# Latent multi-head attention block followed by a routed mixture-of-experts feed-forward

A Trainium2 kernel in raw Bass, and a series of changes to it. Each change is traced through the code, then its result is given.

`Plan` keeps one in-order queue per engine. Each op names the events it waits for, and `run` issues the queues once all ops have been recorded. Attention walks 32 units, one per batch of 512 tokens and group of four heads. In each unit tensor forms scores in PSUM, scalar takes `ACT.Exp` into eight `pt` slots, gpsimd sums those into `acc`, and tensor multiplies them with `v` into bank `CT`. The denominators come from a `ones` matmul over `acc` and are inverted in `rden`, and the product with `ctxT` goes through `wo`, two norms and the router. Work for neighbouring units and batches is interleaved through the `fill` list, `Ring` objects hand out PSUM banks and `pt` slots, and semaphore counts order everything across engines.

## The inputs

The reference program's inputs, by name, type and shape:

~~~text
L0_attn_x: float32 [8, 512, 512]
L0_attn_W_DKV: float32 [512, 128]
L0_attn_b_DKV: float32 [128]
L0_attn_W_DQ: float32 [512, 128]
L0_attn_b_DQ: float32 [128]
L0_attn_W_UK: float32 [128, 512]
L0_attn_b_UK: float32 [512]
L0_attn_W_UV: float32 [128, 512]
L0_attn_b_UV: float32 [512]
L0_attn_W_UQ: float32 [128, 512]
L0_attn_b_UQ: float32 [512]
L0_attn_W_KR: float32 [512, 32]
L0_attn_b_KR: float32 [32]
L0_attn_W_QR: float32 [512, 32]
L0_attn_b_QR: float32 [32]
L0_attn_W_O: float32 [512, 512]
L0_attn_b_O: float32 [512]
L0_ffn_router_weight: float32 [16, 512]
L0_ffn_e_bias: float32 [16]
L0_ffn_w_up: float32 [16, 512, 256]
L0_ffn_w_down: float32 [16, 256, 512]
L0_ffn_shared_up: float32 [512, 1024]
L0_ffn_shared_down: float32 [1024, 512]
~~~

## The kernel

This version passes the check below. Parts that the changes do not touch are left out, as marked.

~~~python
from contextlib import ExitStack
import concourse.bass as bass
from concourse import mybir
F32 = mybir.dt.float32
F32R = mybir.dt.float32r
I32 = mybir.dt.int32
ALU = mybir.AluOpType
ACT = mybir.ActivationFunctionType
AX = mybir.AxisListType
P = 128
D = 512
B = 8
S = 512
T = B * S
NT = T // P
H = 16
HD = 32
LAT = 128
E = 16
FI = 256
SI = 1024
NTILE = (2 * T - E) // P + E
NROW = NTILE * P
EPS = 1e-5
SCALE = 1.0 / (HD ** 0.5)
class Plan:
    ENGINES = ("tensor", "vector", "scalar", "gpsimd", "sync")
    def __init__(self, new_sem):
        self.new_sem = new_sem
        self.queue = {e: [] for e in self.ENGINES}
        self.sem = {e: new_sem("s_" + e) for e in self.ENGINES}
        self.count = {e: 0 for e in self.ENGINES}
        self.dma_sem = {}
        self.dma_count = {}
        self.at = {}
    def op(self, engine, fn, waits=(), done=None):
        self.queue[engine].append((fn, tuple(waits), done is not None and (self.sem[engine], 1)))
        if done is not None:
            self.count[engine] += 1
            self.at[done] = (self.sem[engine], self.count[engine])
    def dma(self, engine, sem, copies, waits=(), done=None):
        if sem not in self.dma_sem:
            self.dma_sem[sem] = self.new_sem("d_" + sem)
            self.dma_count[sem] = 0
        for n, fn in enumerate(copies):
            self.queue[engine].append((fn, tuple(waits) if n == 0 else (), (self.dma_sem[sem], 16)))
            self.dma_count[sem] += 16
        if done is not None:
            self.at[done] = (self.dma_sem[sem], self.dma_count[sem])
    def last(self, name):
        out = []
        for e in ("tensor", "vector", "scalar", "gpsimd"):
            if self.count[e]:
                self.at[f"{name} {e}"] = (self.sem[e], self.count[e])
                out.append(f"{name} {e}")
        for s, c in self.dma_count.items():
            self.at[f"{name} {s}"] = (self.dma_sem[s], c)
            out.append(f"{name} {s}")
        return out
    def run(self, engine, eng):
        reached = {}
        for fn, waits, inc in self.queue[engine]:
            for w in waits:
# ... lines 64 to 66 left out
                if reached.get(sem.name, 0) < value:
                    eng.wait_ge(sem, value)
                    reached[sem.name] = value
            ins = fn(eng)
            if inc:
                ins.then_inc(*inc)
class Ring:
    def __init__(self, n):
        self.n, self.k, self.held = n, 0, [None] * n
    def next(self, reader):
        i = self.k % self.n
        self.k += 1
        before, self.held[i] = self.held[i], reader
        return i, before
class Carve:
    def __init__(self, room):
        self.room, self.at = room, 0
    def __call__(self, shape, dtype=F32):
# ... lines 85 to 89 left out
        if dtype != F32:
            a = a.bitcast(dtype)
        if len(shape) == 3:
            a = a.rearrange("p (a b) -> p a b", b=shape[2])
        if len(shape) == 4:
            a = a.rearrange("p (a b c) -> p a b c", b=shape[2], c=shape[3])
        return a
def placer(nc, stack, tag):
    n = [0]
    def place(shape, dtype=F32):
        n[0] += 1
        return stack.enter_context(nc.sbuf_tensor(f"{tag}{n[0]}", shape, dtype))[:]
    return place
def variance(pl, tag, mv, w, waits):
    pl.op("vector", lambda e: e.tensor_scalar(w[:, 0, :], mv[:, :, 1], EPS, None, ALU.add), waits, f"{tag} ve")
def root(pl, tag, w):
    pl.op("scalar", lambda e: e.activation(w[:, 1, :], w[:, 0, :], ACT.Sqrt), [f"{tag} ve"], f"{tag} sq")
def inverse_root(pl, tag, w):
    ve, s0, r0, t, r = (w[:, i, :] for i in range(5))
    pl.op("vector", lambda e: e.reciprocal(r0, s0), [f"{tag} sq"], f"{tag} r0")
    pl.op("vector", lambda e: e.tensor_tensor(t, r0, r0, ALU.mult), [f"{tag} r0"], f"{tag} t1")
    pl.op("vector", lambda e: e.tensor_tensor(t, t, ve, ALU.mult), [f"{tag} t1"], f"{tag} t2")
    pl.op("vector", lambda e: e.tensor_scalar(t, t, -0.5, 1.5, ALU.mult, ALU.add), [f"{tag} t2"], f"{tag} t3")
    pl.op("vector", lambda e: e.tensor_tensor(r, r0, t, ALU.mult), [f"{tag} t3"], f"{tag} rstd")
def offset(pl, tag, mv, w):
    pl.op("vector", lambda e: e.scalar_tensor_tensor(out=w[:, 3, :], in0=mv[:, :, 0], scalar=-1.0, in1=w[:, 4, :],
                                                     op0=ALU.mult, op1=ALU.mult), [f"{tag} rstd"], f"{tag} off")
def nested(pl, waits, engines):
    for n in engines:
        pl.queue[n].append((lambda e: e.nop(), tuple(waits), False))
def loader(pl):
    def raw(a):
        return a.bitcast(F32) if a.dtype == F32R else a
    def load(eng, sem, pairs, done, waits=()):
        pl.dma(eng, sem, [lambda e, o=o, i=i: e.dma_start(raw(o), raw(i)) for o, i in pairs], waits, done)
    return load
def program(nc, ins, out):
    x_d = ins["L0_attn_x"].rearrange("b (t p) d -> b p t d", p=P)
    out_d = out.rearrange("b s d -> (b s) d")
    dram = lambda n, shape: nc.dram_tensor(n, shape, F32).ap()
# ... lines 130 to 134 left out
    with ExitStack() as ctx:
        pl = Plan(lambda name: ctx.enter_context(nc.semaphore(name)))
        sb = lambda n, s: ctx.enter_context(nc.sbuf_tensor(n, s, F32))
        ident = sb("ident", [P, P])
        lg = sb("lg", [P, NT, E])
        banks = [ctx.enter_context(nc.psum_tensor(f"bank{i}", [P, S], F32)) for i in range(8)]
        pl.dma("sync", "ident", [lambda e: e.dma_start(ident[:], ins["c_ident"])], done="ident")
        with ExitStack() as st:
            tail = attention(pl, ins, placer(nc, st, "a"), banks, ident, lg, x_d, x1_d, h_d, hT_d, kq_d)
        with ExitStack() as st:
            parts = feed_forward(pl, ins, placer(nc, st, "f"), banks, ident, lg, tail, out_d, h_d, hT_d, sh_d, id_d, yp_d)
        with ExitStack() as st:
            combine(pl, placer(nc, st, "c"), x1_d, yp_d, out_d, *parts)
        nested(pl, pl.last("end"), ["sync"])
        block = ctx.enter_context(nc.Block())
        @block.tensor
        def _(e):
            pl.run("tensor", e)
        @block.vector
        def _(e):
            pl.run("vector", e)
        @block.scalar
        def _(e):
            pl.run("scalar", e)
        @block.gpsimd
        def _(e):
            pl.run("gpsimd", e)
        @block.sync
        def _(e):
            pl.run("sync", e)
def attention(pl, ins, tile, banks, ident, lg, x_d, x1_d, h_d, hT_d, kq_d):
    NG = 4
    NU = B * NG
    NP = 8
    RS = 3
    xt = tile([P, 4, D])
    xnT = tile([P, 4, S])
    v = tile([P, 2, 4, D])
    KR = tile([P, 2, 4, S], F32R)
    pt = tile([P, NP, S])
    QR = tile([P, 2, 2, S], F32R)
    Kc = tile([P, RS, 4, S], F32R)
    Qc = tile([P, RS, 4, S], F32R)
    kq = tile([P, 4, S], F32R)
    acc = tile([P, 4, S])
    rden = tile([P, S])
    wdkv = tile([P, 4, LAT])
    wdq = tile([P, 4, LAT])
    wr = tile([P, 4, 2 * HD])
    wuk = tile([P, D])
    wuq = tile([P, D])
    wuv = tile([P, D])
    wo = tile([P, 4, D])
    rwT = tile([P, 4, E])
    pe = tile([2 * HD, S])
    bdkv = tile([P, 1])
    bdq = tile([P, 1])
    br = tile([2 * HD, 1])
    buk = tile([P, NG])
    buq = tile([P, NG])
    buv = tile([P, NG])
    bo = tile([P, D])
    ones = tile([P, HD])
    stats = tile([P, 4, 6])
    mv = tile([P, 4, 2])
    rw = tile([P, 5, 4])
    nstats = tile([P, 2, 4, 6])
    nmv = tile([P, 2, 4, 2])
    nrw = tile([P, 2, 5, 4])
    ckv = tile([P, S])
    cq = tile([P, S])
    krq = tile([2 * HD, S])
    krx = tile([P, 2, S], F32R)
    mx = tile([P, 4, 4])
    ctxT = tile([P, NG, S])
    yb = tile([P, 4, D])
    xb = tile([P, 4, D])
    hs = tile([P, 4, S])
    SC, MX, MS, CT = banks[0:2], banks[2:5], banks[5:7], banks[7]
    ms, mxr, scr, ptr = Ring(2), Ring(3), Ring(2), Ring(NP)
    load = loader(pl)
    col = lambda name: ins[name].rearrange("(p o) -> p o", o=1)
    w4 = lambda n: ins[n].rearrange("(k p) n -> p k n", p=P)
    for i in range(4):
        load("sync", f"x{i}", [(xt[:, i, :], x_d[0, :, i, :])], f"x 0 {i}")
    load("scalar", "w1", [
        (wdkv[:], w4("L0_attn_W_DKV")), (wdq[:], w4("L0_attn_W_DQ")),
        (wr[:, :, 0:HD], w4("L0_attn_W_KR")), (wr[:, :, HD:], w4("L0_attn_W_QR")),
        (bdkv[:], col("L0_attn_b_DKV")), (bdq[:], col("L0_attn_b_DQ")),
        (br[0:HD, :], col("L0_attn_b_KR")), (br[HD:, :], col("L0_attn_b_QR")),
        (pe[0:HD, :], ins["c_pe"]), (pe[HD:, :], ins["c_pe"])], "w1")
    load("sync", "w2", [
        (wuk[:], ins["L0_attn_W_UK"]), (wuq[:], ins["L0_attn_W_UQ"]), (wuv[:], ins["L0_attn_W_UV"]),
        (buk[:], ins["L0_attn_b_UK"]), (buq[:], ins["L0_attn_b_UQ"]),
        (buv[:], ins["L0_attn_b_UV"]), (xb[0:4, :, :], ins["c_sel"])], "w2")
    load("sync", "w3", [(bo[:], ins["L0_attn_b_O"].partition_broadcast(P)),
                        (wo[:], w4("L0_attn_W_O")), (rwT[:], w4("c_rwT"))], "w3")
    pl.op("gpsimd", lambda e: e.memset(ones[:], 1.0), done="ones")
    for z in range(2):
        pl.op("vector", lambda e, z=z: e.tensor_copy(KR[64:68, z, :, :], xb[0:4, :, :]), ["w2"], f"KR sel {z}")
    def front_load(b):
        if b < B:
            load("sync", "x", [(xt[:], x_d[b])], f"x {b}", [f"xT {b - 1}"])
    def front_norm(b):
        t = f"n{b}"
        def stat(half):
            for i in (2 * half, 2 * half + 1):
                pl.op("vector", lambda e, i=i: e.bn_stats(stats[:, i, :], xt[:, i, :]), [f"x {b} {i}" if b == 0 else f"x {b}"],
                      f"{t} st{i}")
            for i in (2 * half, 2 * half + 1):
                pl.op("vector", lambda e, i=i: e.bn_aggr(mv[:, i, :], stats[:, i, :]), [f"{t} st{i}"], f"{t} mv{i}")
            if half:
                variance(pl, t, mv, rw, [f"{t} mv{i}" for i in range(4)])
        def apply(half):
            if half == 0:
                inverse_root(pl, t, rw)
                offset(pl, t, mv, rw)
            for i in (2 * half, 2 * half + 1):
                pl.op("scalar", lambda e, i=i: e.activation(xt[:, i, :], xt[:, i, :], ACT.Identity, bias=rw[:, 3, i:i + 1],
                                                            scale=rw[:, 4, i:i + 1]), [f"{t} off"], f"xn {b} {i}")
        return [lambda: stat(0), lambda: stat(1), lambda: root(pl, t, rw), lambda: apply(0), lambda: apply(1)]
    def front_transpose(b, k):
        ev = f"xnT {b} {k}"
        m, free = ms.next(ev)
        for i in range(4):
            pl.op("tensor", lambda e, i=i: e.transpose(MS[m][:, i * P:(i + 1) * P], xt[:, i, k * P:(k + 1) * P], ident[:]),
                  [free, f"xn {b} {i}", "ident"], f"xTp {b} {k}" if i == 3 else None)
        if k == 3:
            pl.at[f"xT {b}"] = pl.at[f"xTp {b} 3"]
        pl.op("scalar", lambda e: e.copy(xnT[:, k, :], MS[m][:]), [f"xTp {b} {k}", b and f"r {b - 1}" or None], ev)
    def front_proj(b, what):
        w, bias, dst = {"kv": (wdkv, bdkv, ckv), "q": (wdq, bdq, cq), "r": (wr, br, krq)}[what]
        n = 2 * HD if what == "r" else LAT
        ev = f"c{what} {b}"
        m, free = ms.next(ev)
        for k in range(4):
            pl.op("tensor", lambda e, k=k: e.matmul(MS[m][0:n, :], w[:, k, :], xnT[:, k, :], start=k == 0, stop=k == 3),
                  [free, f"xnT {b} {k}", "w1"], f"{what} {b}" if k == 3 else None)
        if what != "r":
            old = [f"U {NG * b - 1} mm", f"v {b - 1} mm"] if b else []
            pl.op("scalar", lambda e: e.activation(dst[:], MS[m][:], ACT.Identity, bias=bias[:]), [f"{what} {b}"] + old, ev)
            return
        pl.op("vector", lambda e: e.scalar_tensor_tensor(out=krq[:], in0=MS[m][0:n, :], scalar=bias[:], in1=pe[:],
                                                         op0=ALU.add, op1=ALU.mult),
              [f"r {b}", "w1", b and f"krl {b - 1}" or None], ev)
        z = b % 2
        used = [f"stack {NG * (b - 2) + 3}", f"KR {b - 2}"] if b >= 2 else []
        pl.op("vector", lambda e: e.tensor_copy(krx[0:64, z, :], krq[:]), [ev] + used, f"krh {b}")
        pl.op("vector", lambda e: e.tensor_tensor(krx[64:128, z, :], krq[:], krx[0:64, z, :], ALU.subtract),
              [f"krh {b}"], f"krl {b}")
        rep = lambda r, k: krx[r:r + HD, z, :].unsqueeze(1).broadcast_to([HD, k, S])
        load("sync", f"KR{z}", [(KR[0:HD, z, :, :], rep(0, 4)), (KR[HD:2 * HD, z, :, :], rep(64, 4)),
                                (QR[0:HD, z, :, :], rep(96, 2)), (QR[HD:2 * HD, z, :, :], rep(32, 2))], f"KR {b}",
             [f"krl {b}"] + ([f"sc {NG * (b - 2) + 3} 3 3"] if b >= 2 else []))
    def front_v(b, i):
        ev = f"v {b} {i}"
        m, free = ms.next(ev)
        mm = f"v {b} mm" if i == 3 else f"vm {b} {i}"
        pl.op("tensor", lambda e: e.matmul(MS[m][:], ckv[:, i * P:(i + 1) * P], wuv[:], start=True, stop=True),
              [free, f"ckv {b}", "w2"], mm)
        pl.op("scalar", lambda e: e.copy(v[:, b % 2, i, :], MS[m][:]),
              [mm] + ([f"pv {NG * (b - 2) + 3} 3"] if b >= 2 else []), ev)
    def stack(u):
        b, g, z = u // NG, u % NG, u % RS
        y = b % 2
        def half(n, what, w, c, bias):
            ev = f"{what}lo {u}"
            mm = f"U {u} mm" if what == "q" else f"Uk {u}"
            m, free = ms.next(ev)
            pl.op("tensor", lambda e: e.matmul(MS[m][:], w[:, g * P:(g + 1) * P], c[:], start=True, stop=True),
                  [free, f"ckv {b}", f"cq {b}", "w2"], mm)
            hi, lo = kq[:, 2 * n, :], kq[:, 2 * n + 1, :]
            pl.op("scalar", lambda e: e.activation(hi, MS[m][:], ACT.Identity, bias=bias[:, g:g + 1]),
                  [mm, u and f"kq {u - 1}" or None], f"{what}hi {u}")
            pl.op("vector", lambda e: e.scalar_tensor_tensor(
                out=lo, in0=MS[m][:], scalar=bias[:, g:g + 1], in1=hi, op0=ALU.add, op1=ALU.subtract),
                [f"{what}hi {u}"], ev)
        def send():
            free = [f"sc {u - RS} 3 3"] if u >= RS else []
            load("sync", f"kq{z}", [(kq_d[z], kq[:])], f"kq {u}", [f"klo {u}", f"qlo {u}", u >= RS and f"stack {u - RS}" or None])
            rep = lambda r: krx[r:r + HD, y, :].unsqueeze(1).broadcast_to([HD, 4, S])
            load("sync", f"st{z}", [(Kc[96:128, z, :, :], rep(0)), (Qc[96:128, z, :, :], rep(32))], f"rope {u}",
                 [f"krl {b}"] + free)
            part = lambda n: kq_d[z, :, n, :].rearrange("(j p) s -> p j s", j=4)
            load("sync", f"st{z}", [(t[HD * k:HD * k + HD, z, :, :], part(n)) for t, k, n in (
                (Kc, 0, 0), (Kc, 1, 0), (Kc, 2, 1), (Qc, 0, 2), (Qc, 1, 3), (Qc, 2, 2))], f"stack {u}", [f"kq {u}"] + free)
        return [lambda: half(0, "k", wuk, ckv, buk), lambda: half(1, "q", wuq, cq, buq), send]
    def top(u, j, i):
        z = u % RS
        m, free = mxr.next(f"mx {u} {j} {i}")
        pl.op("tensor", lambda e: e.matmul(MX[m][:], Qc[:, z, j, i * P:(i + 1) * P], Kc[:, z, j, :], start=True, stop=True),
              [free, f"stack {u}"], f"mxm {u} {j} {i}")
        pl.op("vector", lambda e: e.tensor_reduce(mx[:, i, j:j + 1], MX[m][:], AX.X, ALU.max),
              [f"mxm {u} {j} {i}", u and f"mtp {u - 1}" or None], f"mx {u} {j} {i}")
    def top_rows(u):
        b = u // NG
        m, free = ms.next(f"m {u}")
        for i in range(4):
            pl.op("tensor", lambda e, i=i: e.transpose(MS[m][0:4, i * P:(i + 1) * P], mx[:, i, :], ident[:]),
                  [free, f"mx {u} 3 3"], f"mtp {u}" if i == 3 else None)
        pl.op("scalar", lambda e: e.mul(QR[64:68, b % 2, u % 2, :], MS[m][0:4, :], -1.0),
              [f"mtp {u}", u >= 2 and f"sc {u - 2} 3 3" or None], f"m {u}")
    held = {}
    def scores(u, i, j):
        b, z = u // NG, u % RS
        m, free = scr.next(f"ex {u} {i} {j}")
        last = f"sc {u} {i} {j}"
        pl.op("tensor", lambda e: e.matmul(SC[m][:], Kc[:, z, j, i * P:(i + 1) * P], Qc[:, z, j, :], start=True, stop=False),
              [free, f"stack {u}"])
        pl.op("tensor", lambda e: e.matmul(SC[m][:], KR[0:68, b % 2, j, i * P:(i + 1) * P], QR[0:68, b % 2, u % 2, :],
                                           start=False, stop=True), [f"m {u}", f"KR {b}", "KR sel 1"], last)
        p, used = ptr.next((f"pv {u} {i}", f"ac {u} {max(i, 1)} {j}"))
        held[u, i, j] = p
        pl.op("scalar", lambda e: e.activation(pt[:, p, :], SC[m][:], ACT.Exp, scale=SCALE), [last, *(used or ())],
              f"ex {u} {i} {j}")
        if i:
            a = pt[:, held[u, 0, j], :] if i == 1 else acc[:, j, :]
            pl.op("gpsimd", lambda e: e.tensor_tensor(acc[:, j, :], a, pt[:, p, :], ALU.add),
                  [f"ex {u} {i} {j}", f"ac {u} {i - 1} {j}" if i > 1 else (u and f"den {u - 1}" or None)],
                  f"ac {u} {i} {j}")
    def values(u, i):
        b, g = u // NG, u % NG
        for j in range(4):
            h = 4 * g + j
            p = held[u, i, j]
            pl.op("tensor", lambda e, p=p, j=j, h=h: e.matmul(CT[HD * j:HD * j + HD, :], v[:, b % 2, i, h * HD:h * HD + HD],
                                                              pt[:, p, :], start=i == 0, stop=i == 3),
                  [f"ex {u} {i} {j}", f"v {b} {i}", u and f"ctxc {u - 1}" or None], f"pv {u} {i}" if j == 3 else None)
    def normalise(u):
        b, g = u // NG, u % NG
        def total():
            m, free = ms.next(f"rd {u}")
            for j in range(4):
                pl.op("tensor", lambda e, j=j: e.matmul(MS[m][HD * j:HD * j + HD, :], ones[:], acc[:, j, :], start=True, stop=True),
                      [free, f"ac {u} 3 {j}", "ones"], f"den {u}" if j == 3 else None)
            pl.op("scalar", lambda e: e.copy(rden, MS[m][:]), [f"den {u}", u and f"cx {u - 1}" or None], f"rd {u}")
        def part(n):
            cut = slice(n * P, (n + 1) * P)
            pl.op("vector", lambda e: e.reciprocal(rden[:, cut], rden[:, cut]), [f"rd {u}"], f"rden {u} {n}")
            if n == 3:
                pl.op("gpsimd", lambda e: e.tensor_tensor(ctxT[:, g, :], ctxT[:, g, :], rden, ALU.mult),
                      [f"ctxc {u}", f"rden {u} {n}"], f"cx {u}")
        return [total] + [lambda n=n: part(n) for n in range(4)]
    def keep(u):
        b, g = u // NG, u % NG
        pl.op("scalar", lambda e: e.copy(ctxT[:, g, :], CT[:]), [f"pv {u} 3", b and f"o {b - 1}" or None], f"ctxc {u}")
    def project(b, i):
        ev = f"y {b} {i}"
        m, free = ms.next(ev)
        mm = f"o {b}" if i == 3 else f"om {b} {i}"
        for g in range(NG):
            pl.op("tensor", lambda e, g=g: e.matmul(MS[m][:], ctxT[:, g, i * P:(i + 1) * P], wo[:, g, :],
                                                    start=g == 0, stop=g == 3),
                  [free, f"cx {NG * b + 3}", "w3"], mm if g == 3 else None)
        pl.op("vector", lambda e: e.tensor_tensor(yb[:, i, :], MS[m][:], bo[:], ALU.add),
              [mm, "bias"] + ([f"h2s {b - 1}", f"hTp {b - 1} 3"] if b else []), ev)
    x1v = x1_d.rearrange("(b t p) d -> b p t d", p=P, t=4)
    hv = h_d.rearrange("(b t p) d -> b p t d", p=P, t=4)
    def again(b):
        old = [f"x1s {b - 1}", f"h {b - 1} 3"] if b else ["KR sel 1"]
        load("sync", "x2", [(xb[:], x_d[b])], f"x2 {b}", old)
    def norm(b, part):
        def stat(half):
            tt = f"l{b} {part}"
            for i in (2 * half, 2 * half + 1):
                pl.op("vector", lambda e, i=i: e.bn_stats(nstats[:, part, i, :], (xb if part else yb)[:, i, :]),
                      [f"x1 {b} {i}" if part else f"y {b} {i}"], f"{tt} st{i}")
            for i in (2 * half, 2 * half + 1):
                pl.op("vector", lambda e, i=i: e.bn_aggr(nmv[:, part, i, :], nstats[:, part, i, :]), [f"{tt} st{i}"], f"{tt} mv{i}")
            if half:
                variance(pl, tt, nmv[:, part], nrw[:, part], [f"{tt} mv{i}" for i in range(4)])
        def apply(half):
            tt = f"l{b} {part}"
            if half == 0:
                inverse_root(pl, tt, nrw[:, part])
                offset(pl, tt, nmv[:, part], nrw[:, part])
            for i in (2 * half, 2 * half + 1):
                r, o = nrw[:, part, 4, i:i + 1], nrw[:, part, 3, i:i + 1]
                src = (xb if part else yb)[:, i, :]
                pl.op("scalar", lambda e, i=i, r=r, o=o, src=src: e.activation(yb[:, i, :], src, ACT.Identity, bias=o, scale=r),
                      [f"{tt} off", f"x1 {b} {i}" if part else f"l{b} 0 mv{i}"], f"h {b} {i}" if part else f"yn {b} {i}")
                if part == 0:
                    pl.op("gpsimd", lambda e, i=i: e.tensor_tensor(xb[:, i, :], yb[:, i, :], xb[:, i, :], ALU.add),
                          [f"yn {b} {i}", f"x2 {b}"], f"x1 {b} {i}")
            if half and part == 0:
                load("sync", "x1s", [(x1v[b], xb[:])], f"x1s {b}", [f"x1 {b} 3"])
            if half and part:
                load("sync", "h2s", [(hv[b], yb[:])], f"h2s {b}", [f"h {b} 3"])
        return [lambda: stat(0), lambda: stat(1), lambda: root(pl, f"l{b} {part}", nrw[:, part]), lambda: apply(0), lambda: apply(1)]
    def turn(b, k):
        ev = f"hT {b} {k}"
        m, free = ms.next(ev)
        for i in range(4):
            pl.op("tensor", lambda e, i=i: e.transpose(MS[m][:, i * P:(i + 1) * P], yb[:, i, k * P:(k + 1) * P], ident[:]),
                  [free, f"h {b} {i}"], f"hTp {b} {k}" if i == 3 else None)
        pl.op("scalar", lambda e: e.copy(hs[:, k, :], MS[m][:]),
              [f"hTp {b} {k}"] + ([f"lgm {b - 1}", f"hTs {b - 1}"] if b else []), ev)
        if k == 3:
            load("sync", "hTs", [(hT_d[b], hs[:])], f"hTs {b}", [ev])
    def route(b):
        m, free = ms.next(f"lg {b}")
        for i in range(4):
            for k in range(4):
                pl.op("tensor", lambda e, i=i, k=k: e.matmul(MS[m][:, i * E:(i + 1) * E], hs[:, k, i * P:(i + 1) * P],
                                                             rwT[:, k, :], start=k == 0, stop=k == 3),
                      [free, f"hT {b} {k}", "w3"], f"lgm {b}" if i == 3 and k == 3 else None)
        pl.op("vector", lambda e: e.tensor_copy(lg[:, 4 * b:4 * b + 4, :], MS[m][:, 0:4 * E].rearrange("p (t e) -> p t e", e=E)),
              [f"lgm {b}"], f"lg {b}")
    def after(b):
        return ([lambda i=i: project(b, i) for i in range(4)], norm(b, 0), norm(b, 1),
                [lambda k=k: turn(b, k) for k in range(4)] + [lambda: route(b)])
    def before(b):
        return ([lambda k=k: front_transpose(b, k) for k in range(4)],
                [lambda w=w: front_proj(b, w) for w in ("kv", "q", "r")], [lambda i=i: front_v(b, i) for i in range(4)])
    def mixed(a, b):
        out = []
        for i in range(max(len(a), len(b))):
            out += a[i:i + 1] + b[i:i + 1]
        return out
    for f in front_norm(0):
        f()
    for k in range(4):
        front_transpose(0, k)
    for w in ("kv", "q", "r"):
        front_proj(0, w)
    for f in stack(0) + stack(1):
        f()
    front_load(1)
    for i in range(4):
        front_v(0, i)
    m, free = ms.next("bias")
    for g in range(NG):
        pl.op("tensor", lambda e, g=g: e.matmul(MS[m][:], buv[:, g:g + 1].broadcast_to([P, P]), wo[:, g, :], start=g == 0, stop=g == 3),
              [free, "w2", "w3"], "bias mm" if g == 3 else None)
    pl.op("vector", lambda e: e.tensor_tensor(bo[:], bo[:], MS[m][:], ALU.add), ["bias mm"], "bias")
    for j in range(4):
        for i in range(4):
            top(0, j, i)
    top_rows(0)
    for f in front_norm(1):
        f()
    for u in range(NU):
        b, g = u // NG, u % NG
        if g == 0 and b:
            again(b - 1)
        if g == 2:
            front_load(b + 2)
        mine = after(b - 1)[g] if b else []
        if g < 3:
            other = before(b + 1)[g] if b + 1 < B else []
        else:
            other = front_norm(b + 2) if b + 2 < B else []
        fill = mixed(normalise(u - 1) if u else [], (stack(u + 2) if u + 2 < NU else []) + other[0:1]) + (other[1:] + mine if g == 0 else mixed(mine, other[1:]))
        tops = [(j, i) for j in range(4) for i in range(4)] if u + 1 < NU else []
        nt = nf = 0
        for step in range(16):
            i, j = divmod(step, 4)
            scores(u, i, j)
            while nt < len(tops) and nt < (step + 1) * 16 // 14:
                top(u + 1, *tops[nt])
                nt += 1
            if j == 3 and i:
                values(u, i - 1)
            if step == 1 and u:
                values(u - 1, 3)
                keep(u - 1)
            if step == 14 and tops:
                top_rows(u + 1)
            while nf < len(fill) and step and nf * 15 < len(fill) * step:
                fill[nf]()
                nf += 1
    values(NU - 1, 3)
    keep(NU - 1)
    again(B - 1)
    return normalise(NU - 1) + sum(after(B - 1), [])
def feed_forward(pl, ins, tile, banks, ident, lg, tail, out_d, h_d, hT_d, sh_d, id_d, yp_d):
    NH = 2
    FIRST = 4
    LATER = 6
    LAST = NTILE - 1
    su = tile([P, 4, SI])
    hT = tile([P, NH, 4, S])
# ... lines 517 to 535 left out
    last_scores, last_values = f"sc {4 * B - 1} 3 3", f"pv {4 * B - 1} 3"
    over = [f"lg {B - 1}", f"x1s {B - 1}", f"h2s {B - 1}", f"hTs {B - 1}"]
    slot = {}
    def fetch(b):
        if b < B:
            slot[b], used = htr.next(f"up {b} 7")
            load("sync", f"hT{slot[b]}", [(hT[:, slot[b], :, :], hT_d[b])], f"hT2 {b}",
                 [used or (f"pv {4 * B - 5} 3", last_values)[slot[b]], f"hTs {b}"])
    def shared(b, beside, take, rate=1):
        def step():
            for _ in range(rate):
                if beside:
                    beside.pop(0)()
        start = {0: [last_values, f"ac {4 * B - 1} 3 3", f"ex {4 * B - 1} 3 3", f"mx {4 * B - 1} 3 3"],
                 FIRST: [f"ed {LAST}", f"ear {LAST}", f"yo {LAST}"]}.get(b, [])
        for i in range(8):
            m, free = upr.next(f"ar {b} {i}")
            for k in range(4):
                pl.op("tensor", lambda e, m=m, i=i, k=k: e.matmul(UP[m][:], su[:, k, i * P:(i + 1) * P], hT[:, slot[b], k, :],
                                                                  start=k == 0, stop=k == 3),
                      [free, f"hT2 {b}", "su"] + start, f"up {b} {i}" if k == 3 else None)
            r, used = arr.next(f"aT {b} {i}")
            pl.op("scalar", lambda e, m=m, r=r: e.activation(ar[:, r, :], UP[m][:], ACT.Relu),
                  [f"up {b} {i}", used] + start, f"ar {b} {i}")
            pl.op("scalar", lambda e, r=r, i=i: e.activation(aT[:, i, :], ar[:, r, :], ACT.Square),
                  [f"ar {b} {i}", b and f"dn {b - 1} 3" or None], f"aT {b} {i}")
            step()
        fetch(b + NH)
# ... lines 564 to 571 left out
    def store(b, i, bank):
        r, used = sor.next(f"sos {b} {i}")
        pl.op("scalar", lambda e: e.copy(so[:, r, :], bank[:]), [f"dn {b} {i}", used], f"so {b} {i}")
        load("sync", f"sos{r}", [(shv[4 * b + i], so[:, r, :])], f"sos {b} {i}", [f"so {b} {i}"])
# ... lines 576 to 585 left out
    def prepare():
        load("sync", "wdn", [(wdn[:, e_, :, :], w_in("L0_ffn_w_down", e_)) for e_ in range(LATER)], "wdn first", over)
        load("sync", "tok", [(tok, ins["c_tok"])], "tok", over)
        pl.op("gpsimd", lambda e: e.memset(ids, 0.0), over, "ids 0")
        load("sync", "ids0", [(id_d, ids)], "ids zero", ["ids 0"])
        early()
# ... lines 592 to 613 left out
    return load, shared, FIRST, shv, sl1, sl2, g1, g2
def choose(pl, ins, room, load, lg, TR, te, sl1, sl2, g1, g2, over):
    n = [0]
    prev = list(over)
    def vec(fn, waits=(), done=None):
        name = done or f"choose {n[0]}"
        n[0] += 1
        pl.op("vector", fn, prev + list(waits), name)
        prev[:] = [name]
# ... lines 623 to 739 left out
    def fetch(i):
        k, used = htr.next(f"eT {i}")
        hbuf[i] = k
        pl.dma("gpsimd", f"ht{k}", [
            lambda e: e.indirect_dma_start(ht[:, k, :], None, h_d, bass.IndirectOffsetOnAxis(idx[:, i:i + 1], 0))],
            [used] + (before if i < 3 else []), f"ht {i}")
# ... lines 746 to 750 left out
    def turn(i):
        z = i % 2
        for k in range(4):
            pl.op("tensor", lambda e, k=k: e.transpose(TR[z][:, k * P:(k + 1) * P], ht[:, hbuf[i], k * P:(k + 1) * P], ident[:]),
                  [f"ht {i}", f"hTt {i - 2}" if i >= 2 else "prefix"], f"eT {i}" if k == 3 else None)
        pl.op("scalar", lambda e: e.copy(hTt[:, z, :], TR[z][:]), [f"eT {i}", f"eu {i - 2}" if i >= 2 else None], f"hTt {i}")
        if i + 3 < NTILE:
            fetch(i + 3)
    def up(i):
        z = i % 2
        def go(e, k):
            if k == 0:
                reg[i] = e.value_load(te[0:1, i:i + 1], min_val=0, max_val=(E - 1) * 4 * FI)
            return e.matmul(UP[z][:, 0:FI], hTt[:, z, k * P:(k + 1) * P], wu[:, bass.ds(reg[i] + k * FI, FI)],
                            start=k == 0, stop=k == 3)
# ... lines 766 to 772 left out
    def turn2(i):
        z = i % 2
        for k in range(2):
            pl.op("tensor", lambda e, k=k: e.transpose(T2[z][:, k * P:(k + 1) * P], av[:, z, k * P:(k + 1) * P], ident[:]),
                  [f"eav {i}", f"eaT {i - 2}" if i >= 2 else "idx"], f"eT2 {i}" if k == 1 else None)
        pl.op("vector", lambda e: e.tensor_copy(aT[:, z, :], T2[z][:, 0:FI]), [f"eT2 {i}", f"ed {i - 2}" if i >= 2 else None], f"eaT {i}")
    def down(i):
        z = i % 2
        for k in range(2):
            pl.op("tensor", lambda e, k=k: e.matmul(DN[z][:], aT[:, z, k * P:(k + 1) * P], wd[:, bass.ds(reg[i] + k * D, D)],
                                                    start=k == 0, stop=k == 1),
                  [f"eaT {i}", "wdn", f"yo {i - 2}" if i >= 2 else None], f"ed {i}" if k == 1 else None)
        r, used = yor.next(f"yps {i}")
        pl.op("scalar", lambda e: e.copy(yo[:, r, :], DN[z][:]), [f"ed {i}", used], f"yo {i}")
        load("sync", f"yps{r}", [(ypv[i], yo[:, r, :])], f"yps {i}", [f"yo {i}"])
# ... lines 788 to 796 left out
def combine(pl, tile, x1_d, yp_d, out_d, load, shared, first, shv, sl1, sl2, g1, g2):
    R = 8
# ... lines 799 to 811 left out
    def gather(n):
        if n >= NT:
            return
        t, z = order[n], n % R
        old = over + ([f"cs {order[n - R]}"] if n >= R else [])
        for w, sl in ((ya, sl1), (yc, sl2)):
            pl.dma("gpsimd", f"cg{z}", [lambda e, w=w, sl=sl: e.indirect_dma_start(
                w[:, z, :], None, yp_d, bass.IndirectOffsetOnAxis(sl[:, t:t + 1], 0))], old, f"cg {t}")
        load("sync", f"cx{z}", [(x1[:, z, :], x1v[t])], f"cxl {t}", old)
        if t < early:
            load("sync", f"csh{z}", [(sh[:, z, :], shv[t])], f"csh {t}", old)
    def add(t, base, ready):
        z = place[t] % R
        for w, g, src, before, name in ((ya, g1, base, [ready, f"cg {t}"], f"cf {t}"), (yc, g2, sh[:, z, :], [f"cf {t}"], f"cf2 {t}")):
            old = [f"cs {order[place[t] - R]}"] if place[t] >= R else over
            pl.op("vector", lambda e, w=w, g=g, src=src: e.scalar_tensor_tensor(
                out=sh[:, z, :], in0=w[:, z, :], scalar=g[:, t:t + 1], in1=src, op0=ALU.mult, op1=ALU.add), before + old, name)
        pl.op("vector", lambda e: e.bn_stats(stats[:, z, :], sh[:, z, :]), [f"cf2 {t}"], f"cst {t}")
        pl.op("vector", lambda e: e.bn_aggr(mv[:, z, 0, :], stats[:, z, :]), [f"cst {t}"], f"cmv {t}")
        variance(pl, f"c{t}", mv[:, z], rw[:, z], [f"cmv {t}"])
    def finish(t):
        z = place[t] % R
        root(pl, f"c{t}", rw[:, z])
        inverse_root(pl, f"c{t}", rw[:, z])
        pl.op("vector", lambda e: e.tensor_scalar(sh[:, z, :], sh[:, z, :], mv[:, z, 0, 0:1], rw[:, z, 4, 0:1],
                                                  ALU.subtract, ALU.mult), [f"c{t} rstd"], f"cn {t}")
        pl.op("vector", lambda e: e.tensor_tensor(x1[:, z, :], x1[:, z, :], sh[:, z, :], ALU.add),
              [f"cn {t}", f"cxl {t}"], f"co {t}")
        load("sync", f"cs{z}", [(outv[t], x1[:, z, :])], f"cs {t}", [f"co {t}"])
# ... lines 841 to 843 left out
    def settle():
        for t in late:
            finish(t)
            gather(place[t] + R)
        late.clear()
    def take(b, i, bank):
        t = 4 * b + i
        settle()
        add(t, bank[:], f"dn {b} {i}")
        pl.at[f"so {b} {i}"] = pl.at[f"cf {t}"]
        late.append(t)
    def early_tile(t):
        settle()
        add(t, sh[:, place[t] % R, :], f"csh {t}")
        late.append(t)
    for b in range(first, B):
# ... lines 860 to 862 left out
_INS = ["L0_attn_x", "L0_attn_W_DKV", "L0_attn_b_DKV", "L0_attn_W_DQ", "L0_attn_b_DQ", "L0_attn_W_UK", "L0_attn_b_UK",
        "L0_attn_W_UV", "L0_attn_b_UV", "L0_attn_W_UQ", "L0_attn_b_UQ", "L0_attn_W_KR", "L0_attn_b_KR", "L0_attn_W_QR",
        "L0_attn_b_QR", "L0_attn_W_O", "L0_attn_b_O", "L0_ffn_e_bias", "L0_ffn_w_up",
        "L0_ffn_w_down", "L0_ffn_shared_up", "L0_ffn_shared_down"]
def _constants():
    import math
    import numpy as np
    pos = np.arange(S, dtype=np.float32)[:, None]
    div = np.exp(np.arange(0, HD, 2, dtype=np.float32) * np.float32(-math.log(10000.0) / HD))
    pe = np.zeros((S, HD), np.float32)
    pe[:, 0::2] = np.sin(pos * div)
    pe[:, 1::2] = np.cos(pos * div)
    one = np.ones((4, 4), np.float32)
    return {
        "c_ident": np.eye(P, dtype=np.float32),
        "c_pe": np.ascontiguousarray(pe.T),
        "c_tri": np.triu(np.ones((P, P), np.float32), 1),
        "c_desc": np.arange(E, 0, -1).astype(np.float32),
        "c_low": np.tril(one, -1),
        "c_upp": np.triu(one, 1),
        "c_k128": (P * np.arange(NT)).astype(np.float32),
        "c_tok": np.arange(T, dtype=np.float32).reshape(NT, P).T.copy(),
        "c_sel": np.ascontiguousarray(np.broadcast_to(np.eye(4, dtype=np.float32)[:, :, None], (4, 4, S))),
        "c_tid": np.arange(NTILE + 1).astype(np.float32),
    }
def kernel(**inputs):
    import numpy as np
    import concourse.bacc as bacc
    from concourse.bass_utils import run_bass_kernel_spmd
    nc = bacc.Bacc("TRN2", target_bir_lowering=False, num_devices=1)
    given = {n: np.ascontiguousarray(inputs[n]) for n in _INS}
    given["c_rwT"] = np.ascontiguousarray(np.asarray(inputs["L0_ffn_router_weight"]).T)
    for n in ("L0_attn_b_UK", "L0_attn_b_UQ", "L0_attn_b_UV"):
        given[n] = np.ascontiguousarray(given[n].reshape(D // P, P).T)
    given.update(_constants())
    arrays, aps = {}, {}
    for n, a in given.items():
        arrays[f"in_{n}"] = a
        aps[n] = nc.dram_tensor(f"in_{n}", a.shape, mybir.dt.from_np(a.dtype), kind="ExternalInput").ap()
    out = nc.dram_tensor("out_0", (B, S, D), F32, kind="ExternalOutput").ap()
    program(nc, aps, out)
    r = run_bass_kernel_spmd(nc, [arrays], core_ids=[0])
    return r.results[0]["out_0"]
~~~

## The check

Each version is built for the chip and then run in the instruction-level simulator with its race detector on. The run must end, and the outputs must be finite and agree with the reference within bounds. A version can fail by a data race (a PSUM bank conflict among them), a semaphore race, a deadlock, NaN or inf, wrong values, a read of memory that it has not written, or a refusal by the build. The simulator fills memory that was never written with NaN and refuses most reads of bytes that still belong to an earlier tile.

## Change 1, to the kernel above

~~~diff
--- before.py
+++ after.py
@@ -177,7 +177,6 @@
     Qc = tile([P, RS, 4, S], F32R)
     kq = tile([P, 4, S], F32R)
     acc = tile([P, 4, S])
-    rden = tile([P, S])
     wdkv = tile([P, 4, LAT])
     wdq = tile([P, 4, LAT])
     wr = tile([P, 4, 2 * HD])
@@ -350,7 +349,7 @@
         if i:
             a = pt[:, held[u, 0, j], :] if i == 1 else acc[:, j, :]
             pl.op("gpsimd", lambda e: e.tensor_tensor(acc[:, j, :], a, pt[:, p, :], ALU.add),
-                  [f"ex {u} {i} {j}", f"ac {u} {i - 1} {j}" if i > 1 else (u and f"den {u - 1}" or None)],
+                  [f"ex {u} {i} {j}", f"ac {u} {i - 1} {j}" if i > 1 else (u and (f"cx {u - 1}" if j == 3 else f"den {u - 1}") or None)],
                   f"ac {u} {i} {j}")
     def values(u, i):
         b, g = u // NG, u % NG
@@ -360,6 +359,7 @@
             pl.op("tensor", lambda e, p=p, j=j, h=h: e.matmul(CT[HD * j:HD * j + HD, :], v[:, b % 2, i, h * HD:h * HD + HD],
                                                               pt[:, p, :], start=i == 0, stop=i == 3),
                   [f"ex {u} {i} {j}", f"v {b} {i}", u and f"ctxc {u - 1}" or None], f"pv {u} {i}" if j == 3 else None)
+    rden = acc[:, 3, :]
     def normalise(u):
         b, g = u // NG, u % NG
         def total():
@@ -367,13 +367,12 @@
             for j in range(4):
                 pl.op("tensor", lambda e, j=j: e.matmul(MS[m][HD * j:HD * j + HD, :], ones[:], acc[:, j, :], start=True, stop=True),
                       [free, f"ac {u} 3 {j}", "ones"], f"den {u}" if j == 3 else None)
-            pl.op("scalar", lambda e: e.copy(rden, MS[m][:]), [f"den {u}", u and f"cx {u - 1}" or None], f"rd {u}")
+            pl.op("scalar", lambda e: e.copy(rden, MS[m][:]), [f"den {u}"], f"rd {u}")
         def part(n):
             cut = slice(n * P, (n + 1) * P)
             pl.op("vector", lambda e: e.reciprocal(rden[:, cut], rden[:, cut]), [f"rd {u}"], f"rden {u} {n}")
-            if n == 3:
-                pl.op("gpsimd", lambda e: e.tensor_tensor(ctxT[:, g, :], ctxT[:, g, :], rden, ALU.mult),
-                      [f"ctxc {u}", f"rden {u} {n}"], f"cx {u}")
+            pl.op("vector", lambda e: e.tensor_tensor(ctxT[:, g, cut], ctxT[:, g, cut], rden[:, cut], ALU.mult),
+                  [f"ctxc {u}", f"rden {u} {n}"], f"cx {u}" if n == 3 else f"cxp {u} {n}")
         return [total] + [lambda n=n: part(n) for n in range(4)]
     def keep(u):
         b, g = u // NG, u % NG
@@ -453,6 +452,11 @@
         return out
     for f in front_norm(0):
         f()
+    m, free = ms.next("bias")
+    for g in range(NG):
+        pl.op("tensor", lambda e, g=g: e.matmul(MS[m][:], buv[:, g:g + 1].broadcast_to([P, P]), wo[:, g, :], start=g == 0, stop=g == 3),
+              ["w2", "w3"], "bias mm" if g == 3 else None)
+    pl.op("vector", lambda e: e.tensor_tensor(bo[:], bo[:], MS[m][:], ALU.add), ["bias mm"], "bias")
     for k in range(4):
         front_transpose(0, k)
     for w in ("kv", "q", "r"):
@@ -462,11 +466,6 @@
     front_load(1)
     for i in range(4):
         front_v(0, i)
-    m, free = ms.next("bias")
-    for g in range(NG):
-        pl.op("tensor", lambda e, g=g: e.matmul(MS[m][:], buv[:, g:g + 1].broadcast_to([P, P]), wo[:, g, :], start=g == 0, stop=g == 3),
-              [free, "w2", "w3"], "bias mm" if g == 3 else None)
-    pl.op("vector", lambda e: e.tensor_tensor(bo[:], bo[:], MS[m][:], ALU.add), ["bias mm"], "bias")
     for j in range(4):
         for i in range(4):
             top(0, j, i)
@@ -484,27 +483,24 @@
             other = before(b + 1)[g] if b + 1 < B else []
         else:
             other = front_norm(b + 2) if b + 2 < B else []
-        fill = mixed(normalise(u - 1) if u else [], (stack(u + 2) if u + 2 < NU else []) + other[0:1]) + (other[1:] + mine if g == 0 else mixed(mine, other[1:]))
+        fill = mixed(normalise(u - 1) if u else [], (stack(u + 2) if u + 2 < NU else []) + other[0:1]) + mixed(mine, other[1:])
         tops = [(j, i) for j in range(4) for i in range(4)] if u + 1 < NU else []
         nt = nf = 0
         for step in range(16):
             i, j = divmod(step, 4)
             scores(u, i, j)
-            while nt < len(tops) and nt < (step + 1) * 16 // 14:
+            while nt < len(tops) and nt < (step + 1) * 5 // 4:
                 top(u + 1, *tops[nt])
                 nt += 1
             if j == 3 and i:
                 values(u, i - 1)
-            if step == 1 and u:
-                values(u - 1, 3)
-                keep(u - 1)
-            if step == 14 and tops:
+            if step == 13 and tops:
                 top_rows(u + 1)
-            while nf < len(fill) and step and nf * 15 < len(fill) * step:
+            while nf < len(fill) and (nf * 16 < len(fill) * (step + 1)):
                 fill[nf]()
                 nf += 1
-    values(NU - 1, 3)
-    keep(NU - 1)
+        values(u, 3)
+        keep(u)
     again(B - 1)
     return normalise(NU - 1) + sum(after(B - 1), [])
 def feed_forward(pl, ins, tile, banks, ident, lg, tail, out_d, h_d, hT_d, sh_d, id_d, yp_d):
~~~

The change places `rden` in `acc[:, 3, :]`, moves the `ctxT` multiply to vector in four cuts, computes the bias earlier, and reorders each unit. Two things are to be checked: whether the first bias matmul may write its `MS` bank without waiting on `free`, and whether the gpsimd wait on `cx {u - 1}` forms no cycle with the vector, scalar and tensor queues.

`ms` is a two-slot `Ring`, and `ms.next("bias")` is now its first call, since `front_norm(0)` takes no bank. It returns slot 0 and the initial `None`, so `MS[0]` has no earlier user to wait for. Slot 0 goes next to `front_transpose(0, 1)`, whose `free` is `bias`, the vector add that reads the bank.

`ac {u} 1 3` is queued at step 7, and `cx {u - 1}` now sits on vector as `part(3)`. Its place is latest in unit 1: item 8 of 11, step 11; every later unit has it by step 10. It needs `ctxc {u - 1}`, queued in the previous unit, and `rd {u - 1}`, queued at step 0 behind `den {u - 1}`, which needs the previous unit's adds, `ones` and an `MS` bank whose reader was queued before this unit.

The first scalar op needing `ac {u} 1 3` is `ex {u} 2 3` at step 11, through its `pt` slot. Nothing that `cx` or the vector ops ahead of it wait for stands behind that exponential, so no circle closes. `rd {u}` follows `cx {u - 1}` through `den {u}`, `ac {u} 3 3` and `ac {u} 1 3`.

Verdict: it passes the check.

Result: the version passed the check.

## Change 2, on top of change 1

~~~diff
--- before.py
+++ after.py
@@ -111,9 +111,6 @@
     pl.op("vector", lambda e: e.tensor_tensor(t, t, ve, ALU.mult), [f"{tag} t1"], f"{tag} t2")
     pl.op("vector", lambda e: e.tensor_scalar(t, t, -0.5, 1.5, ALU.mult, ALU.add), [f"{tag} t2"], f"{tag} t3")
     pl.op("vector", lambda e: e.tensor_tensor(r, r0, t, ALU.mult), [f"{tag} t3"], f"{tag} rstd")
-def offset(pl, tag, mv, w):
-    pl.op("vector", lambda e: e.scalar_tensor_tensor(out=w[:, 3, :], in0=mv[:, :, 0], scalar=-1.0, in1=w[:, 4, :],
-                                                     op0=ALU.mult, op1=ALU.mult), [f"{tag} rstd"], f"{tag} off")
 def nested(pl, waits, engines):
     for n in engines:
         pl.queue[n].append((lambda e: e.nop(), tuple(waits), False))
@@ -191,7 +188,7 @@
     br = tile([2 * HD, 1])
     buk = tile([P, NG])
     buq = tile([P, NG])
-    buv = tile([P, NG])
+    buv = tile([P, D])
     bo = tile([P, D])
     ones = tile([P, HD])
     stats = tile([P, 4, 6])
@@ -225,7 +222,7 @@
     load("sync", "w2", [
         (wuk[:], ins["L0_attn_W_UK"]), (wuq[:], ins["L0_attn_W_UQ"]), (wuv[:], ins["L0_attn_W_UV"]),
         (buk[:], ins["L0_attn_b_UK"]), (buq[:], ins["L0_attn_b_UQ"]),
-        (buv[:], ins["L0_attn_b_UV"]), (xb[0:4, :, :], ins["c_sel"])], "w2")
+        (buv[:], ins["L0_attn_b_UV"].partition_broadcast(P)), (xb[0:4, :, :], ins["c_sel"])], "w2")
     load("sync", "w3", [(bo[:], ins["L0_attn_b_O"].partition_broadcast(P)),
                         (wo[:], w4("L0_attn_W_O")), (rwT[:], w4("c_rwT"))], "w3")
     pl.op("gpsimd", lambda e: e.memset(ones[:], 1.0), done="ones")
@@ -247,10 +244,9 @@
         def apply(half):
             if half == 0:
                 inverse_root(pl, t, rw)
-                offset(pl, t, mv, rw)
             for i in (2 * half, 2 * half + 1):
-                pl.op("scalar", lambda e, i=i: e.activation(xt[:, i, :], xt[:, i, :], ACT.Identity, bias=rw[:, 3, i:i + 1],
-                                                            scale=rw[:, 4, i:i + 1]), [f"{t} off"], f"xn {b} {i}")
+                pl.op("vector", lambda e, i=i: e.tensor_scalar(xt[:, i, :], xt[:, i, :], mv[:, i, 0:1], rw[:, 4, i:i + 1],
+                                                               ALU.subtract, ALU.mult), [f"{t} rstd"], f"xn {b} {i}")
         return [lambda: stat(0), lambda: stat(1), lambda: root(pl, t, rw), lambda: apply(0), lambda: apply(1)]
     def front_transpose(b, k):
         ev = f"xnT {b} {k}"
@@ -291,7 +287,7 @@
         mm = f"v {b} mm" if i == 3 else f"vm {b} {i}"
         pl.op("tensor", lambda e: e.matmul(MS[m][:], ckv[:, i * P:(i + 1) * P], wuv[:], start=True, stop=True),
               [free, f"ckv {b}", "w2"], mm)
-        pl.op("scalar", lambda e: e.copy(v[:, b % 2, i, :], MS[m][:]),
+        pl.op("vector", lambda e: e.tensor_tensor(v[:, b % 2, i, :], MS[m][:], buv[:], ALU.add),
               [mm] + ([f"pv {NG * (b - 2) + 3} 3"] if b >= 2 else []), ev)
     def stack(u):
         b, g, z = u // NG, u % NG, u % RS
@@ -386,7 +382,7 @@
                                                     start=g == 0, stop=g == 3),
                   [free, f"cx {NG * b + 3}", "w3"], mm if g == 3 else None)
         pl.op("vector", lambda e: e.tensor_tensor(yb[:, i, :], MS[m][:], bo[:], ALU.add),
-              [mm, "bias"] + ([f"h2s {b - 1}", f"hTp {b - 1} 3"] if b else []), ev)
+              [mm, "w3"] + ([f"h2s {b - 1}", f"hTp {b - 1} 3"] if b else []), ev)
     x1v = x1_d.rearrange("(b t p) d -> b p t d", p=P, t=4)
     hv = h_d.rearrange("(b t p) d -> b p t d", p=P, t=4)
     def again(b):
@@ -406,12 +402,12 @@
             tt = f"l{b} {part}"
             if half == 0:
                 inverse_root(pl, tt, nrw[:, part])
-                offset(pl, tt, nmv[:, part], nrw[:, part])
             for i in (2 * half, 2 * half + 1):
-                r, o = nrw[:, part, 4, i:i + 1], nrw[:, part, 3, i:i + 1]
+                r = nrw[:, part, 4, i:i + 1]
                 src = (xb if part else yb)[:, i, :]
-                pl.op("scalar", lambda e, i=i, r=r, o=o, src=src: e.activation(yb[:, i, :], src, ACT.Identity, bias=o, scale=r),
-                      [f"{tt} off", f"x1 {b} {i}" if part else f"l{b} 0 mv{i}"], f"h {b} {i}" if part else f"yn {b} {i}")
+                pl.op("vector", lambda e, i=i, r=r, src=src: e.tensor_scalar(yb[:, i, :], src, nmv[:, part, i, 0:1], r,
+                                                                             ALU.subtract, ALU.mult),
+                      [f"{tt} rstd", f"x1 {b} {i}" if part else f"l{b} 0 mv{i}"], f"h {b} {i}" if part else f"yn {b} {i}")
                 if part == 0:
                     pl.op("gpsimd", lambda e, i=i: e.tensor_tensor(xb[:, i, :], yb[:, i, :], xb[:, i, :], ALU.add),
                           [f"yn {b} {i}", f"x2 {b}"], f"x1 {b} {i}")
@@ -452,11 +448,6 @@
         return out
     for f in front_norm(0):
         f()
-    m, free = ms.next("bias")
-    for g in range(NG):
-        pl.op("tensor", lambda e, g=g: e.matmul(MS[m][:], buv[:, g:g + 1].broadcast_to([P, P]), wo[:, g, :], start=g == 0, stop=g == 3),
-              ["w2", "w3"], "bias mm" if g == 3 else None)
-    pl.op("vector", lambda e: e.tensor_tensor(bo[:], bo[:], MS[m][:], ALU.add), ["bias mm"], "bias")
     for k in range(4):
         front_transpose(0, k)
     for w in ("kv", "q", "r"):
@@ -888,7 +879,7 @@
     nc = bacc.Bacc("TRN2", target_bir_lowering=False, num_devices=1)
     given = {n: np.ascontiguousarray(inputs[n]) for n in _INS}
     given["c_rwT"] = np.ascontiguousarray(np.asarray(inputs["L0_ffn_router_weight"]).T)
-    for n in ("L0_attn_b_UK", "L0_attn_b_UQ", "L0_attn_b_UV"):
+    for n in ("L0_attn_b_UK", "L0_attn_b_UQ"):
         given[n] = np.ascontiguousarray(given[n].reshape(D // P, P).T)
     given.update(_constants())
     arrays, aps = {}, {}
~~~

The change adds `buv` to `v` directly instead of folding it into `bo`, and applies the attention norms on vector with `tensor_scalar`, dropping `offset`. Two things are to be checked: whether `buv` added before the weighted sum reaches `yb` with the same weight as the folded bias, and whether all accesses to `xt`, `yb`, `v` and `nmv` stay ordered with their writers on vector.

`values` multiplies `v` by unnormalised `pt`, while `total` sums the same exponentials over all four `i` and all partitions, and `rden` divides by that sum. A row `buv` added to every token of `v` therefore enters `ctxT` with weight one, and `project` turns it into `buv` times `wo`, the product that the removed block added to `bo`. `kernel` no longer reshapes the vector, and `partition_broadcast(P)` lays its 512 values along the columns of `v`. `y` now waits on `w3`, which loads `bo`.

`xn {b} {i}` waits on `rstd`, a later vector increment than the `mv` ops. The Trainium skill, "VectorE: DVE Perf Modes", names such a semaphore as one remedy for a stale same-engine read-after-write. Transposes wait on `xn`, and the reload of `xt` waits on `xT`.

In `yb`, gpsimd reads after `yn`, `h` overwrites after `x1 {b} {i}`, and the next `y` waits on `h2s` and `hTp`. `v` is rewritten after `pv {NG * (b - 2) + 3} 3`, and `values` waits on `v {b} {i}`. `nmv` is written and read on vector alone, and its next `bn_aggr` waits on the next batch's `st{i}`, a vector increment queued behind the readers. Subtracting the mean and multiplying by `rstd` equals the former scale and bias.

Verdict: it passes the check.

Result: the version passed the check.

## Change 3, on top of change 1

~~~diff
--- before.py
+++ after.py
@@ -177,6 +177,7 @@
     Qc = tile([P, RS, 4, S], F32R)
     kq = tile([P, 4, S], F32R)
     acc = tile([P, 4, S])
+    rden = tile([P, S])
     wdkv = tile([P, 4, LAT])
     wdq = tile([P, 4, LAT])
     wr = tile([P, 4, 2 * HD])
@@ -349,7 +350,7 @@
         if i:
             a = pt[:, held[u, 0, j], :] if i == 1 else acc[:, j, :]
             pl.op("gpsimd", lambda e: e.tensor_tensor(acc[:, j, :], a, pt[:, p, :], ALU.add),
-                  [f"ex {u} {i} {j}", f"ac {u} {i - 1} {j}" if i > 1 else (u and (f"cx {u - 1}" if j == 3 else f"den {u - 1}") or None)],
+                  [f"ex {u} {i} {j}", f"ac {u} {i - 1} {j}" if i > 1 else (u and f"den {u - 1}" or None)],
                   f"ac {u} {i} {j}")
     def values(u, i):
         b, g = u // NG, u % NG
@@ -367,12 +368,13 @@
             for j in range(4):
                 pl.op("tensor", lambda e, j=j: e.matmul(MS[m][HD * j:HD * j + HD, :], ones[:], acc[:, j, :], start=True, stop=True),
                       [free, f"ac {u} 3 {j}", "ones"], f"den {u}" if j == 3 else None)
-            pl.op("scalar", lambda e: e.copy(rden, MS[m][:]), [f"den {u}"], f"rd {u}")
+            pl.op("scalar", lambda e: e.copy(rden, MS[m][:]), [f"den {u}", u and f"cx {u - 1}" or None], f"rd {u}")
         def part(n):
             cut = slice(n * P, (n + 1) * P)
             pl.op("vector", lambda e: e.reciprocal(rden[:, cut], rden[:, cut]), [f"rd {u}"], f"rden {u} {n}")
-            pl.op("vector", lambda e: e.tensor_tensor(ctxT[:, g, cut], ctxT[:, g, cut], rden[:, cut], ALU.mult),
-                  [f"ctxc {u}", f"rden {u} {n}"], f"cx {u}" if n == 3 else f"cxp {u} {n}")
+            if n == 3:
+                pl.op("gpsimd", lambda e: e.tensor_tensor(ctxT[:, g, :], ctxT[:, g, :], rden, ALU.mult),
+                      [f"ctxc {u}", f"rden {u} {n}"], f"cx {u}")
         return [total] + [lambda n=n: part(n) for n in range(4)]
     def keep(u):
         b, g = u // NG, u % NG
@@ -452,11 +454,6 @@
         return out
     for f in front_norm(0):
         f()
-    m, free = ms.next("bias")
-    for g in range(NG):
-        pl.op("tensor", lambda e, g=g: e.matmul(MS[m][:], buv[:, g:g + 1].broadcast_to([P, P]), wo[:, g, :], start=g == 0, stop=g == 3),
-              ["w2", "w3"], "bias mm" if g == 3 else None)
-    pl.op("vector", lambda e: e.tensor_tensor(bo[:], bo[:], MS[m][:], ALU.add), ["bias mm"], "bias")
     for k in range(4):
         front_transpose(0, k)
     for w in ("kv", "q", "r"):
@@ -466,6 +463,11 @@
     front_load(1)
     for i in range(4):
         front_v(0, i)
+    m, free = ms.next("bias")
+    for g in range(NG):
+        pl.op("tensor", lambda e, g=g: e.matmul(MS[m][:], buv[:, g:g + 1].broadcast_to([P, P]), wo[:, g, :], start=g == 0, stop=g == 3),
+              [free, "w2", "w3"], "bias mm" if g == 3 else None)
+    pl.op("vector", lambda e: e.tensor_tensor(bo[:], bo[:], MS[m][:], ALU.add), ["bias mm"], "bias")
     for j in range(4):
         for i in range(4):
             top(0, j, i)
@@ -489,16 +491,16 @@
         for step in range(16):
             i, j = divmod(step, 4)
             scores(u, i, j)
-            while nt < len(tops) and nt < (step + 1) * 5 // 4:
+            while nt < len(tops) and nt < (step + 1) * 16 // 15:
                 top(u + 1, *tops[nt])
                 nt += 1
             if j == 3 and i:
                 values(u, i - 1)
-            if step == 13 and tops:
-                top_rows(u + 1)
             while nf < len(fill) and (nf * 16 < len(fill) * (step + 1)):
                 fill[nf]()
                 nf += 1
+        if tops:
+            top_rows(u + 1)
         values(u, 3)
         keep(u)
     again(B - 1)
~~~

The change allocates a `rden` tile, relaxes the wait of `ac {u} 1 3` to `den`, returns the `ctxT` multiply to gpsimd, and moves the bias block and `top_rows` later. Two things are to be checked: whether `top_rows(u + 1)` is queued before any score that needs its row, and whether the bytes `rden` names in `normalise` stay free of the next unit's `acc` writes until `cx` reads them.

`(step + 1) * 16 // 15` is 16 at step 14, so all sixteen `top` calls precede the end of the step loop. `top_rows(u + 1)` follows that loop, and `scores(u + 1, ...)` starts in the next pass with its second matmul waiting on `m {u + 1}`. That order holds.

`rden = tile([P, S])` is added near the top of `attention`, but `rden = acc[:, 3, :]` below `values` is still there and runs later. The closures in `normalise` therefore name `acc[:, 3, :]`, and the new tile is never touched. `ac 1 1 3` writes those 512 columns at step 7 of unit 1, waiting only on `ex 1 1 3` and `den 0`; `den 0` comes before `rd 0` and all four reciprocals.

`rden 0 1` is item 4 of 11 in `fill`, queued on vector at step 5. `ex 1 1 3` waits for `sc 1 1 3` on tensor, and the last `top` ahead of it is the seventh, whose `MX` bank waits for the fourth reduction, queued at step 3. Nothing orders the reciprocal of step 5 before the gpsimd write, so both write the same columns unordered. Cuts 2 and 3 are queued later still and are exposed to the new sum.

Verdict: it fails with a data race.

Result: the version failed with a data race.

~~~text
RaceCondition: Single-core race (core 0)
WRITE(a10) without proper synchronization with prior op WRITE(a10) which is DVE instruction #84, but this WRITE is only synchronized with DVE instructions through #80.
Prior Instruction I-9154 : DVE Reciprocal out=[dt.float32@a10_set+1664:[[2048, 128], [1, 128]]] in=[dt.float32@a10_set+1664:[[2048, 128], [1, 128]]]  update:S[s_vector]++1
Current Instruction I-15692 :  PL TensorTensor wait:S[s_scalar]>=60 out=[dt.float32@a10_set+1536:[[2048, 128], [1, 512]]] in=[dt.float32@a5_set+1536:[[4096, 128], [1, 512]], dt.float32@a5_set+3584:[[4096, 128], [1, 512]]] op=AluOpType.add  update:S[s_gpsimd]++1
~~~

## Change 4, to the kernel above

~~~diff
--- before.py
+++ after.py
@@ -453,6 +453,11 @@
         return out
     for f in front_norm(0):
         f()
+    m, free = ms.next("bias")
+    for g in range(NG):
+        pl.op("tensor", lambda e, g=g: e.matmul(MS[m][:], buv[:, g:g + 1].broadcast_to([P, P]), wo[:, g, :], start=g == 0, stop=g == 3),
+              ["w2", "w3"], "bias mm" if g == 3 else None)
+    pl.op("vector", lambda e: e.tensor_tensor(bo[:], bo[:], MS[m][:], ALU.add), ["bias mm"], "bias")
     for k in range(4):
         front_transpose(0, k)
     for w in ("kv", "q", "r"):
@@ -484,27 +489,24 @@
             other = before(b + 1)[g] if b + 1 < B else []
         else:
             other = front_norm(b + 2) if b + 2 < B else []
-        fill = mixed(normalise(u - 1) if u else [], (stack(u + 2) if u + 2 < NU else []) + other[0:1]) + (other[1:] + mine if g == 0 else mixed(mine, other[1:]))
+        fill = mixed(normalise(u - 1) if u else [], (stack(u + 2) if u + 2 < NU else []) + other[0:1]) + mixed(mine, other[1:])
         tops = [(j, i) for j in range(4) for i in range(4)] if u + 1 < NU else []
         nt = nf = 0
         for step in range(16):
             i, j = divmod(step, 4)
             scores(u, i, j)
-            while nt < len(tops) and nt < (step + 1) * 16 // 14:
+            while nt < len(tops) and nt < (step + 1) * 16 // 15:
                 top(u + 1, *tops[nt])
                 nt += 1
             if j == 3 and i:
                 values(u, i - 1)
-            if step == 1 and u:
-                values(u - 1, 3)
-                keep(u - 1)
-            if step == 14 and tops:
-                top_rows(u + 1)
-            while nf < len(fill) and step and nf * 15 < len(fill) * step:
+            while nf < len(fill) and (nf * 16 < len(fill) * (step + 1)):
                 fill[nf]()
                 nf += 1
-    values(NU - 1, 3)
-    keep(NU - 1)
+        if tops:
+            top_rows(u + 1)
+        values(u, 3)
+        keep(u)
     again(B - 1)
     return normalise(NU - 1) + sum(after(B - 1), [])
 def feed_forward(pl, ins, tile, banks, ident, lg, tail, out_d, h_d, hT_d, sh_d, id_d, yp_d):
~~~

The change adds a bias block after `front_norm(0)` and moves `values(u, 3)`, `keep(u)` and `top_rows(u + 1)` to the end of each unit. Two things are to be checked: whether `bo` takes in the `buv` product exactly once, with every wait on `bias mm` and `bias` reachable in queue order, and whether `keep(u)` writes `ctxT` only after `o {b - 1}` has read it.

The diff adds a bias block before `front_transpose(0, 0)` and leaves the one after `front_v(0, 3)` in place, so `bias mm` and `bias` are each recorded twice. `op` stores waits as names, and `self.at[done]` keeps one pair per name. The queues run after `attention` has returned, so both names mean the second block: tensor increment 17 and vector increment 26.

The first bias add is vector's 18th increment, and it waits for tensor 17. The early block took `ms` slot 0, so `front_transpose(0, 1)`, the next user of slot 0, waits on `bias`, which is vector 26. That transpose gives tensor increment 3, ahead of 17, and vector 26 stands behind 18. Each queue waits for an entry behind the other's blocked head, and scalar is stuck waiting for `xTp 0 1`. Two adds would also put the product into `bo` twice, but neither add ever starts.

`o {b - 1}` marks the last `project` matmul that reads `ctxT`, queued within unit 4b's `fill`. `keep(u)` comes after that list and waits on it, so this place is ordered. The queues have already stopped in the prologue.

Verdict: it deadlocks.

Result: the version deadlocked.

~~~text
DeadlockException: Deadlock detected!
simulate(): machine quiescent with 52 timeline(s) still parked — deadlock:
  core 0 I-12488: parked on SemWait { wait: SyncWait { sync_type: semaphore, id: 100, ant_name: Some("s_tensor"), wait_mode: sem_ge_imm, wait_value: Some(3), wait_reg: None }, receive_overhead_ns: 8 }
  core 0 I-12490: parked on DeviceAcquire { device: Engine { engine: Activation, component: WAIT_STAGE }, role: OTHER, parts: DeviceParts { mask: 65535, mode: 0 } }
  core 0 I-12492: parked on DeviceAcquire { device: Engine { engine: Activation, component: WAIT_STAGE }, role: OTHER, parts: DeviceParts { mask: 65535, mode: 0 } }
  core 0 I-12494: parked on DeviceAcquire { device: Engine { engine: Activation, component: WAIT_STAGE }, role: OTHER, parts: DeviceParts { mask: 65535, mode: 0 } }
[cut]
~~~
